# Start-up schedule: order of weight, table and product transfers on the sync queue, and order of the weight splits in the first step

A Trainium2 kernel in raw Bass, reviewed for correctness before it was run.

## The reference

~~~python
import numpy as np
import jax
import jax.numpy as jnp
def _softmax(x, axis=-1):
    return jax.nn.softmax(x, axis=axis)
def _gelu(x):
    return jax.nn.gelu(x, approximate=True)
def _silu(x):
    return jax.nn.silu(x)
def _sigmoid(x):
    return jax.nn.sigmoid(x)
def _layernorm(x, axis=-1, eps=1e-05):
    m = jnp.mean(x, axis=axis, keepdims=True)
    v = jnp.var(x, axis=axis, keepdims=True)
    return (x - m) / jnp.sqrt(v + eps)
def _scatter_add(tgt, idx, src, axis=0):
    return tgt.at[idx].add(src)
def _segment_sum(src, seg, n):
    return jax.ops.segment_sum(src, seg, n)
kernel_name = 'mk_dlrm_tower_d1_rec_r8_28e3a6'
def setup_inputs(seed: int=0):
    np.random.seed(seed)
    _w = jnp.asarray
    def _rec_inputs():
        import jax
        import jax.numpy as jnp
        _tk = jax.random.key(seed)
        dense_ctx = jax.random.normal(jax.random.fold_in(_tk, 190), (2048, 16), jnp.float32)
        ids = jnp.stack([jax.random.randint(jax.random.fold_in(_tk, 200 + f), (2048,), 0, v, jnp.int32) for f, v in enumerate([12500, 1250, 1000, 125000, 1250, 1250, 12500, 1000, 1000, 1000, 1250, 1250, 12500, 1000, 1250, 1250, 1250, 1250, 12500, 12500, 1250, 12500, 1250, 1250, 1250, 1250, 1000])], axis=1)
        tbl_0 = 0.05 * jax.random.normal(jax.random.fold_in(_tk, 500 + 0), (12500, 128), jnp.float32)
        tbl_1 = 0.05 * jax.random.normal(jax.random.fold_in(_tk, 500 + 1), (1250, 128), jnp.float32)
        tbl_2 = 0.05 * jax.random.normal(jax.random.fold_in(_tk, 500 + 2), (1000, 128), jnp.float32)
        tbl_3 = 0.05 * jax.random.normal(jax.random.fold_in(_tk, 500 + 3), (125000, 128), jnp.float32)
        tbl_4 = 0.05 * jax.random.normal(jax.random.fold_in(_tk, 500 + 4), (1250, 128), jnp.float32)
        tbl_5 = 0.05 * jax.random.normal(jax.random.fold_in(_tk, 500 + 5), (1250, 128), jnp.float32)
        tbl_6 = 0.05 * jax.random.normal(jax.random.fold_in(_tk, 500 + 6), (12500, 128), jnp.float32)
        tbl_7 = 0.05 * jax.random.normal(jax.random.fold_in(_tk, 500 + 7), (1000, 128), jnp.float32)
        tbl_8 = 0.05 * jax.random.normal(jax.random.fold_in(_tk, 500 + 8), (1000, 128), jnp.float32)
        tbl_9 = 0.05 * jax.random.normal(jax.random.fold_in(_tk, 500 + 9), (1000, 128), jnp.float32)
        tbl_10 = 0.05 * jax.random.normal(jax.random.fold_in(_tk, 500 + 10), (1250, 128), jnp.float32)
        tbl_11 = 0.05 * jax.random.normal(jax.random.fold_in(_tk, 500 + 11), (1250, 128), jnp.float32)
        tbl_12 = 0.05 * jax.random.normal(jax.random.fold_in(_tk, 500 + 12), (12500, 128), jnp.float32)
        tbl_13 = 0.05 * jax.random.normal(jax.random.fold_in(_tk, 500 + 13), (1000, 128), jnp.float32)
        tbl_14 = 0.05 * jax.random.normal(jax.random.fold_in(_tk, 500 + 14), (1250, 128), jnp.float32)
        tbl_15 = 0.05 * jax.random.normal(jax.random.fold_in(_tk, 500 + 15), (1250, 128), jnp.float32)
        tbl_16 = 0.05 * jax.random.normal(jax.random.fold_in(_tk, 500 + 16), (1250, 128), jnp.float32)
        tbl_17 = 0.05 * jax.random.normal(jax.random.fold_in(_tk, 500 + 17), (1250, 128), jnp.float32)
        tbl_18 = 0.05 * jax.random.normal(jax.random.fold_in(_tk, 500 + 18), (12500, 128), jnp.float32)
        tbl_19 = 0.05 * jax.random.normal(jax.random.fold_in(_tk, 500 + 19), (12500, 128), jnp.float32)
        tbl_20 = 0.05 * jax.random.normal(jax.random.fold_in(_tk, 500 + 20), (1250, 128), jnp.float32)
        tbl_21 = 0.05 * jax.random.normal(jax.random.fold_in(_tk, 500 + 21), (12500, 128), jnp.float32)
        tbl_22 = 0.05 * jax.random.normal(jax.random.fold_in(_tk, 500 + 22), (1250, 128), jnp.float32)
        tbl_23 = 0.05 * jax.random.normal(jax.random.fold_in(_tk, 500 + 23), (1250, 128), jnp.float32)
        tbl_24 = 0.05 * jax.random.normal(jax.random.fold_in(_tk, 500 + 24), (1250, 128), jnp.float32)
        tbl_25 = 0.05 * jax.random.normal(jax.random.fold_in(_tk, 500 + 25), (1250, 128), jnp.float32)
        tbl_26 = 0.05 * jax.random.normal(jax.random.fold_in(_tk, 500 + 26), (1000, 128), jnp.float32)
        _rk = jax.random.fold_in(_tk, 7)
        W_top1 = 0.0161733 * jax.random.normal(jax.random.fold_in(_tk, 801), (3823, 512), jnp.float32)
        W_top2 = 0.0441942 * jax.random.normal(jax.random.fold_in(_tk, 802), (512, 256), jnp.float32)
        W_top3 = 0.0625 * jax.random.normal(jax.random.fold_in(_tk, 803), (256, 1), jnp.float32)
        b_top1 = jnp.zeros((512,), jnp.float32)
        b_top2 = jnp.zeros((256,), jnp.float32)
        return (dense_ctx, ids, tbl_0, tbl_1, tbl_2, tbl_3, tbl_4, tbl_5, tbl_6, tbl_7, tbl_8, tbl_9, tbl_10, tbl_11, tbl_12, tbl_13, tbl_14, tbl_15, tbl_16, tbl_17, tbl_18, tbl_19, tbl_20, tbl_21, tbl_22, tbl_23, tbl_24, tbl_25, tbl_26, W_top1, b_top1, W_top2, b_top2, W_top3)
    dense_ctx, ids, tbl_0, tbl_1, tbl_2, tbl_3, tbl_4, tbl_5, tbl_6, tbl_7, tbl_8, tbl_9, tbl_10, tbl_11, tbl_12, tbl_13, tbl_14, tbl_15, tbl_16, tbl_17, tbl_18, tbl_19, tbl_20, tbl_21, tbl_22, tbl_23, tbl_24, tbl_25, tbl_26, W_top1, b_top1, W_top2, b_top2, W_top3 = _rec_inputs()
    def _L0_rec_setup():
        import jax, jax.numpy as jnp
        import numpy as np
        NUM_FEATURES = 27
        FEATURE_DIM = 128
        BATCH = 2048
        _TRIU_I, _TRIU_J = np.triu_indices(NUM_FEATURES, k=1)
        key = jax.random.key(seed)
        embeddings = jax.random.normal(key, (BATCH, NUM_FEATURES, FEATURE_DIM), dtype=jnp.float32)
        return {'embeddings': embeddings}
    _L0_rec_all = _L0_rec_setup()
    _L0_rec_in = {k: v for k, v in _L0_rec_all.items() if k in ()}
    del _L0_rec_all
    return {'dense_ctx': dense_ctx, 'ids': ids, 'tbl_0': tbl_0, 'tbl_1': tbl_1, 'tbl_2': tbl_2, 'tbl_3': tbl_3, 'tbl_4': tbl_4, 'tbl_5': tbl_5, 'tbl_6': tbl_6, 'tbl_7': tbl_7, 'tbl_8': tbl_8, 'tbl_9': tbl_9, 'tbl_10': tbl_10, 'tbl_11': tbl_11, 'tbl_12': tbl_12, 'tbl_13': tbl_13, 'tbl_14': tbl_14, 'tbl_15': tbl_15, 'tbl_16': tbl_16, 'tbl_17': tbl_17, 'tbl_18': tbl_18, 'tbl_19': tbl_19, 'tbl_20': tbl_20, 'tbl_21': tbl_21, 'tbl_22': tbl_22, 'tbl_23': tbl_23, 'tbl_24': tbl_24, 'tbl_25': tbl_25, 'tbl_26': tbl_26, 'W_top1': W_top1, 'b_top1': b_top1, 'W_top2': W_top2, 'b_top2': b_top2, 'W_top3': W_top3}
def reference(dense_ctx, ids, tbl_0, tbl_1, tbl_2, tbl_3, tbl_4, tbl_5, tbl_6, tbl_7, tbl_8, tbl_9, tbl_10, tbl_11, tbl_12, tbl_13, tbl_14, tbl_15, tbl_16, tbl_17, tbl_18, tbl_19, tbl_20, tbl_21, tbl_22, tbl_23, tbl_24, tbl_25, tbl_26, W_top1, b_top1, W_top2, b_top2, W_top3):
    import jax
    import jax.numpy as jnp
    def _L0_rec_ref(embeddings):
        import jax, jax.numpy as jnp
        import numpy as np
        NUM_FEATURES = 27
        FEATURE_DIM = 128
        BATCH = 2048
        _TRIU_I, _TRIU_J = np.triu_indices(NUM_FEATURES, k=1)
        B = embeddings.shape[0]
        interactions = jnp.einsum('bfd,bgd->bfg', embeddings, embeddings)
        flat_interactions = interactions[:, _TRIU_I, _TRIU_J]
        flat_embeddings = embeddings.reshape(B, -1)
        return jnp.concatenate([flat_embeddings, flat_interactions], axis=1)
    e = jnp.stack([tbl_0[ids[:, 0]], tbl_1[ids[:, 1]], tbl_2[ids[:, 2]], tbl_3[ids[:, 3]], tbl_4[ids[:, 4]], tbl_5[ids[:, 5]], tbl_6[ids[:, 6]], tbl_7[ids[:, 7]], tbl_8[ids[:, 8]], tbl_9[ids[:, 9]], tbl_10[ids[:, 10]], tbl_11[ids[:, 11]], tbl_12[ids[:, 12]], tbl_13[ids[:, 13]], tbl_14[ids[:, 14]], tbl_15[ids[:, 15]], tbl_16[ids[:, 16]], tbl_17[ids[:, 17]], tbl_18[ids[:, 18]], tbl_19[ids[:, 19]], tbl_20[ids[:, 20]], tbl_21[ids[:, 21]], tbl_22[ids[:, 22]], tbl_23[ids[:, 23]], tbl_24[ids[:, 24]], tbl_25[ids[:, 25]], tbl_26[ids[:, 26]]], axis=1)
    z = _L0_rec_ref(e)
    z = z.reshape(z.shape[0], -1)
    h = jnp.concatenate([z, dense_ctx], axis=1)
    h = jnp.maximum(h @ W_top1 + b_top1, 0.0)
    h = jnp.maximum(h @ W_top2 + b_top2, 0.0)
    y = h @ W_top3
    return y
_drawn_inputs = setup_inputs
def setup_inputs(seed=0):
    import zlib
    import numpy as np
    out = dict(_drawn_inputs(seed))
    spreads = {'b_top1': (0.0, 0.1), 'b_top2': (0.0, 0.1)}
    factors = {}
    for name, (base, spread) in spreads.items():
        noise = np.random.default_rng([zlib.crc32(name.encode()), seed]).standard_normal(out[name].shape)
        drawn = base * np.exp(spread * noise) if base else spread * noise
        out[name] = jnp.asarray(drawn.astype(out[name].dtype))
    for name, factor in factors.items():
        out[name] = (out[name] * factor).astype(out[name].dtype)
    return out
~~~

## The kernel before

This version passed the check below.

~~~python
from contextlib import ExitStack
import numpy as np
import concourse.bass as bass
from concourse import mybir
F32 = mybir.dt.float32
F32R = mybir.dt.float32r
I32 = mybir.dt.int32
ALU = mybir.AluOpType
ACT = mybir.ActivationFunctionType
P = 128
FEATURES = 27
DIM = 128
BATCH = 2048
DENSE = 16
H1 = 512
H2 = 256
TILES = BATCH // P
CHUNK = 4
CHUNKS = [list(range(max(s, 0), s + CHUNK)) for s in range(FEATURES % CHUNK - CHUNK, FEATURES, CHUNK)]
NQ = len(CHUNKS)
HIDDEN_BLOCKS = H1 // P
PROJECTED = 2
PLAIN = FEATURES - PROJECTED
WIDE = DIM + H1
GROUP = 4
DIST = (FEATURES - 1) // 2
RUNS = FEATURES - 1
PAIRS = FEATURES * (FEATURES - 1) // 2
HALF = PAIRS - DIST * RUNS
DENSE_AT = PAIRS
ONE_AT = DENSE_AT + DENSE
EXTRA_BLOCKS = -(-(ONE_AT + 1) // P)
EXTRAS = EXTRA_BLOCKS * P
EXTRA_BLOCK = PLAIN
PROJECTED_BLOCK = PLAIN + EXTRA_BLOCKS
K_BLOCKS = FEATURES + EXTRA_BLOCKS
W_PAIRS = K_BLOCKS // 2
W_ORDER = [0, 1, 2, W_PAIRS - 1, *range(3, W_PAIRS - 1)]
W_AHEAD = 6
BLOCK32 = 32
assert K_BLOCKS % 2 == 0 and PROJECTED_BLOCK == K_BLOCKS - 2 and PROJECTED == 2
ACT_LEAVE = 3
def multiplied_slots(q, n):
    return [s for s in CHUNKS[q] if s < PLAIN or n == 0]
def block_of(slot):
    return slot if slot < PLAIN else PROJECTED_BLOCK + slot - PLAIN
def pairs_loaded(q):
    return max(W_ORDER.index(block_of(s) // 2) for s in CHUNKS[q]) + 1
def feature_order(table_rows):
    last = sorted(range(FEATURES), key=lambda f: (table_rows[f], f))[:PROJECTED]
    return [f for f in range(FEATURES) if f not in last] + last
def extra_rows(order):
    flat = [(FEATURES + 1) * f + k for f in range(RUNS) for k in range(1, DIST + 1)]
    flat += [(FEATURES + 1) * f + DIST + 1 for f in range(HALF)]
    rows = []
    for v in flat:
        i, j = sorted(order[slot] for slot in divmod(v, FEATURES))
        rows.append(FEATURES * DIM + i * FEATURES - i * (i + 1) // 2 + j - i - 1)
    assert sorted(rows) == list(range(FEATURES * DIM, FEATURES * DIM + PAIRS))
    return rows
class Tile:
    def __init__(self, t, half, parity):
        self.t, self.half, self.parity = t, half, parity
    def chunks(self, q):
        return self.t * NQ + (q + 1)
    def bank(self, q):
        return (self.parity * NQ + q) % 2
def tile_of(t):
    return Tile(t, t // 2, t % 2)
def over_tiles(engine, body):
    body(tile_of(0), None, 0)
    body(tile_of(1), tile_of(0), 1)
    with engine.Fori(1, TILES // 2) as i:
        even = Tile(i * 2, i, 0)
        odd = Tile(i * 2 + 1, i, 1)
        body(even, Tile(i * 2 - 1, i - 1, 1), 2)
        body(odd, even, 3)
    body(None, tile_of(TILES - 1), TILES)
def build(nc, ids, dense, tables, order, w_blocks, w2, b2, w3, out):
    table_rows = tables[PLAIN].shape[0]
    parts = max(n for n in range(1, P + 1) if table_rows % n == 0)
    part_rows = table_rows // parts
    groups = PROJECTED * part_rows // GROUP
    assert tables[PLAIN + 1].shape[0] == table_rows and part_rows % GROUP == 0
    wide_tables = [nc.dram_tensor(f"wide_table{i}", (table_rows, WIDE), F32, kind="Internal").ap()
                   for i in range(PROJECTED)]
    with ExitStack() as ctx:
        def sb(name, shape, dt=F32):
            return ctx.enter_context(nc.sbuf_tensor(name, shape, dt))
        def pb(name):
            return ctx.enter_context(nc.psum_tensor(name, [P, 512], F32))
        def sem(name):
            return ctx.enter_context(nc.semaphore(name))
        w_hi = sb("w_hi", [P, K_BLOCKS, H1], F32R)
        align = 32
        area_at = -(-nc.sbuf_base // align) * align
        sb("w_area", [P, K_BLOCKS * H1 + align // 4])
        w_raw = nc.alloc_sbuf_tensor_at("w_raw", [P, K_BLOCKS, H1], F32, offset=area_at)
        w_lo = nc.alloc_sbuf_tensor_at("w_lo", [P, K_BLOCKS, H1], F32R, offset=area_at)
        w2_sb = sb("w2_sb", [P, HIDDEN_BLOCKS, H2])
        b2_sb = sb("b2_sb", [P, H2])
        w3_sb = sb("w3_sb", [P, H2])
        ident = sb("ident", [P, P])
        ids_sb = [sb(f"ids{b}", [P, FEATURES], I32) for b in range(2)]
        rows = sb("rows", [P, PLAIN, DIM])
        wide_rows = [sb(f"wide_rows{i}", [P, WIDE]) for i in range(PROJECTED)]
        embT = [sb(f"embT{b}", [P, P * FEATURES]) for b in range(2)]
        embT_v = [e[:, :].rearrange("d (s f) -> d s f", f=FEATURES) for e in embT]
        emb_hi = [sb(f"emb_hi{b}", [P, CHUNK * P], F32R) for b in range(2)]
        emb_lo = [sb(f"emb_lo{b}", [P, CHUNK * P], F32R) for b in range(2)]
        extra = [sb(f"extra{b}", [P, EXTRAS]) for b in range(2)]
        extra_hi = sb("extra_hi", [P, GROUP * P], F32R)
        extra_lo = sb("extra_lo", [P, GROUP * P], F32R)
        y = [sb(f"y{b}", [P, 1]) for b in range(2)]
        late = sb("late", [P, 2 * H1 + 2 * H2 + FEATURES * (BLOCK32 + FEATURES)])
        h1 = late[:, 0:H1]
        h1T = late[:, H1:2 * H1]
        h2 = late[:, 2 * H1:2 * H1 + H2]
        h2w = late[:, 2 * H1 + H2:2 * H1 + 2 * H2]
        prod32_at = 2 * H1 + 2 * H2
        prod_at = prod32_at + FEATURES * BLOCK32
        prod32 = late[:, prod32_at:prod_at].rearrange("p (g f) -> p g f", f=BLOCK32)
        prod = late[:, prod_at:prod_at + FEATURES * FEATURES]
        table_end = PROJECTED * part_rows * DIM
        table_raw = late[:parts, 0:table_end].rearrange("p (i r d) -> p i r d", i=PROJECTED, r=part_rows)
        leaving_more = sb("leaving_more", [P, 2 * H1])
        leaving = [half[:parts, k * H1:(k + 1) * H1]
                   for half in (late[:, table_end:table_end + 2 * H1], leaving_more) for k in range(2)]
        acc = [pb(f"acc{b}") for b in range(2)]
        trans = [pb(f"trans{b}") for b in range(2)]
        gram = ctx.enter_context(nc.psum_tensor("gram", [P, BLOCK32, BLOCK32], F32))
        misc = pb("misc")
        second = pb("second")
        project = [acc[1][:, :], second[:, :],
                   *(gram[:, g:g + BLOCK32 // 2, :].rearrange("p s g -> p (s g)") for g in (0, BLOCK32 // 2))]
        w_loaded = [sem(f"w_loaded{s}") for s in range(W_AHEAD)]
        small_loaded = sem("small_loaded")
        ids_loaded = [sem(f"ids_loaded{b}") for b in range(2)]
        dense_loaded = [sem(f"dense_loaded{b}") for b in range(2)]
        gathered = [sem(f"gathered{q}") for q in range(NQ)]
        stored = [sem(f"stored{b}") for b in range(2)]
        ident_zero = sem("ident_zero")
        ident_ready = sem("ident_ready")
        cleared = sem("cleared")
        gram_cleared = sem("gram_cleared")
        table_loaded = [sem(f"table_loaded{i}") for i in range(PROJECTED)]
        table_transposed = sem("table_transposed")
        table_hi_ready = sem("table_hi_ready")
        table_lo_ready = sem("table_lo_ready")
        table_projected = sem("table_projected")
        act_leaving = sem("act_leaving")
        dve_leaving = sem("dve_leaving")
        products_stored = sem("products_stored")
        embeddings_stored = sem("embeddings_stored")
        projection_summed = sem("projection_summed")
        acc_summed = sem("acc_summed")
        w_hi_ready = sem("w_hi_ready")
        w_lo_ready = sem("w_lo_ready")
        rows_free = sem("rows_free")
        transposed = sem("transposed")
        hi_ready = sem("hi_ready")
        lo_ready = sem("lo_ready")
        raw_ready = sem("raw_ready")
        multiplied = sem("multiplied")
        gram_ready = sem("gram_ready")
        prod32_ready = sem("prod32_ready")
        prod_ready = sem("prod_ready")
        extra_ready = sem("extra_ready")
        extra_transposed = sem("extra_transposed")
        extra_hi_ready = sem("extra_hi_ready")
        extra_lo_ready = sem("extra_lo_ready")
        acc_ready = sem("acc_ready")
        h1_ready = sem("h1_ready")
        h1_transposed = sem("h1_transposed")
        h1T_ready = sem("h1T_ready")
        second_ready = sem("second_ready")
        h2_ready = sem("h2_ready")
        y_ready = sem("y_ready")
        def by_block(tile):
            return tile[:, :].rearrange("d (k n) -> d k n", n=P)[:, :, :parts]
        def first_step(split_weights, split_table, products_leave, split_chunk):
            assert groups == 4
            split_weights(0)
            split_weights(1)
            split_chunk(0)
            split_table(0)
            split_weights(2)
            split_weights(3)
            split_chunk(1)
            split_table(1)
            products_leave(0)
            split_weights(4)
            split_weights(5)
            split_chunk(2)
            split_table(2)
            products_leave(1)
            split_weights(6)
            split_weights(7)
            split_chunk(3)
            split_table(3)
            products_leave(2)
            split_weights(8)
            split_weights(9)
            split_chunk(4)
            products_leave(3)
            split_weights(10)
            split_weights(11)
            split_chunk(5)
            split_weights(12)
            split_weights(13)
            split_chunk(6)
            split_weights(14)
        block = ctx.enter_context(nc.Block())
        @block.sync
        def _(sp):
            def load_ids(t, row, parity):
                sp.dma_start(ids_sb[parity][:, :], ids[row, :]).then_inc(ids_loaded[parity], 16)
            load_ids(0, bass.ds(0, P), 0)
            load_ids(1, bass.ds(P, P), 1)
            def load_table(i):
                sp.dma_start(table_raw[:, i], tables[PLAIN + i].rearrange("(p r) d -> p r d", r=part_rows)
                             ).then_inc(table_loaded[i], 16)
            for at, pair in enumerate(W_ORDER):
                if at >= W_AHEAD:
                    sp.wait_ge(w_lo_ready, at - W_AHEAD + 1)
                sp.dma_start(w_raw[:, 2 * pair:2 * pair + 2, :],
                             w_blocks[2 * pair:2 * pair + 2].rearrange("k p n -> p k n")
                             ).then_inc(w_loaded[at % W_AHEAD], 16)
                if at < PROJECTED:
                    load_table(at)
                if at == W_AHEAD:
                    for i in range(PROJECTED):
                        sp.wait_ge(table_loaded[i], 16)
                        sp.dma_start(wide_tables[i].rearrange("(p r) c -> p r c", r=part_rows)[:, :, 0:DIM],
                                     table_raw[:, i]).then_inc(embeddings_stored, 16)
            sp.dma_start(w2_sb[:, :, :], w2.rearrange("(k p) n -> p k n", p=P)).then_inc(small_loaded, 16)
            sp.dma_start(b2_sb[:, :], b2.partition_broadcast(P)).then_inc(small_loaded, 16)
            sp.dma_start(w3_sb[:, :], w3.partition_broadcast(P)).then_inc(small_loaded, 16)
            def step(tile, prev, n):
                if tile is not None:
                    if n >= 2:
                        sp.wait_ge(transposed, tile.t * NQ - NQ)
                        load_ids(tile.t, bass.ds(tile.t * P, P), tile.parity)
                        sp.wait_ge(extra_transposed, tile.t - 1)
                    else:
                        sp.wait_ge(cleared, 4)
                    sp.dma_start(extra[tile.parity][:, DENSE_AT:ONE_AT],
                                 dense[bass.ds(tile.t * P, P), :]).then_inc(dense_loaded[tile.parity], 16)
                if prev is not None and n >= 2:
                    store(Tile(prev.t - 1, prev.half if prev.parity else prev.half - 1, 1 - prev.parity))
            def store(done):
                sp.wait_ge(y_ready, done.t + 1)
                sp.dma_start(out[bass.ds(done.t * P, P), :], y[done.parity][:, :]).then_inc(
                    stored[done.parity], 16)
            over_tiles(sp, step)
            store(tile_of(TILES - 1))
            for b in range(2):
                sp.wait_ge(stored[b], 16 * (TILES // 2))
        @block.gpsimd
        def _(pool):
            nc.gpsimd.memset(ident[:, :], 0.0).then_inc(ident_zero, 1)
            pool.wait_ge(ident_zero, 1)
            nc.gpsimd.affine_select(out=ident[:, :], in_=ident[:, :], compare_op=ALU.not_equal, fill=1.0,
                                    base=0, pattern=[[-1, P]], channel_multiplier=1).then_inc(ident_ready, 1)
            def step(tile, prev, n):
                if tile is None:
                    return
                pool.wait_ge(ids_loaded[tile.parity], tile.half * 16 + 16)
                for q, slots in enumerate(CHUNKS):
                    if n >= 1:
                        pool.wait_ge(transposed, tile.chunks(q) - NQ)
                    pool.sem_inc(rows_free, 1)
                    for slot in slots:
                        if slot == PLAIN and n == 1:
                            pool.wait_ge(embeddings_stored, 16 * PROJECTED)
                            pool.wait_ge(products_stored, 16 * PROJECTED * part_rows)
                        elif slot == PLAIN and n >= 2:
                            pool.wait_ge(acc_summed, tile.t)
                            pool.sem_inc(rows_free, 1)
                        if slot < PLAIN:
                            to, table = rows[:, slot, :], tables[slot]
                        elif n == 0:
                            to, table = wide_rows[slot - PLAIN][:, 0:DIM], tables[slot]
                        else:
                            to, table = wide_rows[slot - PLAIN][:, :], wide_tables[slot - PLAIN]
                        nc.gpsimd.indirect_dma_start(
                            to, None, table,
                            bass.IndirectOffsetOnAxis(ap=ids_sb[tile.parity][:, order[slot]:order[slot] + 1], axis=0),
                        ).then_inc(gathered[q], 16)
            over_tiles(pool, step)
        @block.scalar
        def _(act):
            def split_weights(at):
                k = 2 * W_ORDER[at]
                act.wait_ge(w_loaded[at % W_AHEAD], 16 * (at // W_AHEAD + 1))
                nc.scalar.copy(w_hi[:, k:k + 2, :], w_raw[:, k:k + 2, :]).then_inc(w_hi_ready, 1)
            def table_hi(g):
                act.wait_ge(table_transposed, g + 1)
                if g >= 1:
                    act.wait_ge(table_projected, g)
                nc.scalar.copy(by_block(extra_hi), by_block(misc)).then_inc(table_hi_ready, 1)
            def products_leave(g):
                act.wait_ge(table_projected, g + 1)
                if g >= 1:
                    act.wait_ge(products_stored, 16 * GROUP * g)
                for k in range(ACT_LEAVE):
                    nc.scalar.copy(leaving[k], project[k][:parts, :]).then_inc(act_leaving, 1)
                act.wait_ge(act_leaving, ACT_LEAVE * (g + 1))
                act.wait_ge(dve_leaving, (GROUP - ACT_LEAVE) * (g + 1))
                i, r0 = divmod(g * GROUP, part_rows)
                for k in range(GROUP):
                    dst = wide_tables[i].rearrange("(p r) c -> p r c", r=part_rows)[:, r0 + k, DIM:]
                    act.dma_start(dst, leaving[k]).then_inc(products_stored, 16)
            def embedding_hi(tile, q, n):
                width = len(multiplied_slots(q, n)) * P
                b = tile.bank(q)
                act.wait_ge(transposed, tile.chunks(q))
                if n >= 1 or q >= 2:
                    act.wait_ge(multiplied, tile.chunks(q) - 2)
                nc.scalar.copy(emb_hi[b][:, :width], trans[b][:, :width]).then_inc(hi_ready, 1)
            def compact_products(prev, n):
                act.wait_ge(prod32_ready, prev.t + 1)
                if n >= 2:
                    act.wait_ge(extra_ready, prev.t * 2)
                nc.scalar.copy(prod.rearrange("p (g f) -> p g f", f=FEATURES),
                               prod32[:, :, 0:FEATURES]).then_inc(prod_ready, 1)
            def extras_hi(prev, n):
                act.wait_ge(extra_transposed, prev.t + 1)
                if n >= 2:
                    act.wait_ge(acc_ready, prev.t)
                nc.scalar.copy(extra_hi[:, :EXTRAS], misc[:, :EXTRAS]).then_inc(extra_hi_ready, 1)
            def relu1(prev, n):
                act.wait_ge(acc_summed, prev.t + 1)
                nc.scalar.activation(h1, h1, ACT.Relu).then_inc(h1_ready, 1)
            def copy_h1T(prev, n):
                act.wait_ge(h1_transposed, prev.t + 1)
                if n >= 2:
                    act.wait_ge(second_ready, prev.t)
                nc.scalar.copy(h1T, misc[:, :]).then_inc(h1T_ready, 1)
            def step(tile, prev, n):
                if n == 0:
                    first_step(split_weights, table_hi, products_leave, lambda q: embedding_hi(tile, q, n))
                    return
                before = {1: compact_products, 2: extras_hi, 3: relu1, 4: copy_h1T}
                for q in range(NQ):
                    if prev is not None and q in before:
                        before[q](prev, n)
                    if tile is not None:
                        embedding_hi(tile, q, n)
            over_tiles(act, step)
        @block.vector
        def _(dve):
            for b in range(2):
                nc.vector.memset(extra[b][:, ONE_AT:], 0.0).then_inc(cleared, 1)
            dve.wait_ge(cleared, 2)
            for b in range(2):
                nc.vector.memset(extra[b][:, ONE_AT:ONE_AT + 1], 1.0).then_inc(cleared, 1)
            def split_weights(at):
                k = 2 * W_ORDER[at]
                dve.wait_ge(w_hi_ready, at + 1)
                nc.vector.tensor_tensor(w_lo[:, k:k + 2, :], w_raw[:, k:k + 2, :],
                                        w_hi[:, k:k + 2, :].bitcast(F32), ALU.subtract).then_inc(w_lo_ready, 1)
            def table_lo(g):
                dve.wait_ge(table_hi_ready, g + 1)
                nc.vector.tensor_tensor(by_block(extra_lo), by_block(misc), by_block(extra_hi).bitcast(F32),
                                        ALU.subtract).then_inc(table_lo_ready, 1)
            def products_leave(g):
                dve.wait_ge(table_projected, g + 1)
                if g >= 1:
                    dve.wait_ge(products_stored, 16 * GROUP * g)
                for k in range(ACT_LEAVE, GROUP):
                    nc.vector.tensor_copy(leaving[k], project[k][:parts, :]).then_inc(dve_leaving, 1)
                if g == groups - 1:
                    dve.wait_ge(dve_leaving, (GROUP - ACT_LEAVE) * groups)
                    dve.wait_ge(act_leaving, ACT_LEAVE * groups)
                    nc.vector.memset(gram[:, :, :], 0.0).then_inc(gram_cleared, 1)
            def embedding_lo(tile, q, n):
                count = len(CHUNKS[q])
                b = tile.bank(q)
                width = len(multiplied_slots(q, n)) * P
                dve.wait_ge(hi_ready, tile.chunks(q))
                nc.vector.tensor_tensor(emb_lo[b][:, :width], trans[b][:, :width],
                                        emb_hi[b][:, :width].bitcast(F32), ALU.subtract).then_inc(lo_ready, 1)
                if q == 0 and n >= 2:
                    dve.wait_ge(gram_ready, tile.t - 1)
                f0 = CHUNKS[q][0]
                nc.vector.tensor_copy(
                    embT_v[tile.parity][:, :, f0:f0 + count],
                    trans[b][:, :count * P].rearrange("d (f s) -> d s f", f=count)).then_inc(raw_ready, 1)
            def products_by_sample(prev, n):
                dve.wait_ge(gram_ready, prev.t + 1)
                if n == 1:
                    dve.wait_ge(embeddings_stored, 16 * PROJECTED)
                    dve.wait_ge(products_stored, 16 * PROJECTED * part_rows)
                else:
                    dve.wait_ge(prod_ready, prev.t)
                nc.vector.transpose(prod32,
                                    gram[:, :, 0:FEATURES].rearrange("p s g -> p g s")).then_inc(prod32_ready, 1)
            def extras(prev, n):
                dve.wait_ge(prod_ready, prev.t + 1)
                if n >= 3:
                    dve.wait_ge(extra_transposed, prev.t - 1)
                runs = prod[:, 0:RUNS * (FEATURES + 1)].rearrange("p (f k) -> p f k", k=FEATURES + 1)
                nc.vector.tensor_copy(extra[prev.parity][:, 0:RUNS * DIST].rearrange("p (f k) -> p f k", k=DIST),
                                      runs[:, :, 1:DIST + 1]).then_inc(extra_ready, 1)
                nc.vector.tensor_copy(extra[prev.parity][:, RUNS * DIST:PAIRS],
                                      runs[:, 0:HALF, DIST + 1]).then_inc(extra_ready, 1)
            def extras_lo(prev, n):
                dve.wait_ge(extra_hi_ready, prev.t + 1)
                nc.vector.tensor_tensor(extra_lo[:, :EXTRAS], misc[:, :EXTRAS], extra_hi[:, :EXTRAS].bitcast(F32),
                                        ALU.subtract).then_inc(extra_lo_ready, 1)
            def sum_projections(prev, n):
                if n == 1:
                    return
                dve.wait_ge(gathered[NQ - 1], prev.t * (16 * len(CHUNKS[-1])) + 16 * len(CHUNKS[-1]))
                nc.vector.tensor_tensor(wide_rows[0][:, DIM:], wide_rows[0][:, DIM:], wide_rows[1][:, DIM:],
                                        ALU.add).then_inc(projection_summed, 1)
            def sum_first_layer(prev, n):
                dve.wait_ge(acc_ready, prev.t + 1)
                if n == 1:
                    nc.vector.tensor_copy(h1, acc[prev.parity][:, :]).then_inc(acc_summed, 1)
                    return
                dve.wait_ge(projection_summed, prev.t)
                dve.wait_ge(h1_transposed, prev.t)
                nc.vector.tensor_tensor(h1, acc[prev.parity][:, :], wide_rows[0][:, DIM:],
                                        ALU.add).then_inc(acc_summed, 1)
            def last_layers(prev, n):
                if n == 1:
                    dve.wait_ge(small_loaded, 48)
                dve.wait_ge(second_ready, prev.t + 1)
                if n >= 2:
                    dve.wait_ge(y_ready, prev.t)
                nc.vector.tensor_tensor(h2, second[:, :H2], b2_sb[:, :], ALU.add).then_inc(h2_ready, 1)
                dve.wait_ge(h2_ready, prev.t + 1)
                if n >= 3:
                    dve.wait_ge(stored[prev.parity], prev.half * 16)
                nc.vector.scalar_tensor_tensor(out=h2w, in0=h2, scalar=0.0, in1=w3_sb[:, :],
                                               op0=ALU.max, op1=ALU.mult,
                                               accum_out=y[prev.parity][:, :]).then_inc(y_ready, 1)
            def step(tile, prev, n):
                if n == 0:
                    first_step(split_weights, table_lo, products_leave, lambda q: embedding_lo(tile, q, n))
                    return
                before = {1: [products_by_sample, extras], 2: [extras_lo, sum_projections],
                          3: [sum_first_layer], 5: [last_layers]}
                for q in range(NQ):
                    if prev is not None:
                        for work in before.get(q, []):
                            work(prev, n)
                    if tile is not None:
                        embedding_lo(tile, q, n)
            over_tiles(dve, step)
        @block.tensor
        def _(pe):
            pe.wait_ge(ident_ready, 1)
            def transpose_rows(tile, q, n):
                pe.wait_ge(gathered[q], tile.t * (16 * len(CHUNKS[q])) + 16 * len(CHUNKS[q]))
                if n >= 1 or q >= 2:
                    pe.wait_ge(raw_ready, tile.chunks(q) - 2)
                for a, slot in enumerate(CHUNKS[q]):
                    gathered_rows = rows[:, slot, :] if slot < PLAIN else wide_rows[slot - PLAIN][:, 0:DIM]
                    last = nc.tensor.transpose(trans[tile.bank(q)][:, a * P:(a + 1) * P], gathered_rows, ident[:, :])
                last.then_inc(transposed, 1)
            def three_passes(into, hi, lo, k, first, final):
                nc.tensor.matmul(into, hi, w_hi[:, k, :], start=first, stop=False)
                nc.tensor.matmul(into, hi, w_lo[:, k, :], start=False, stop=False)
                return nc.tensor.matmul(into, lo, w_hi[:, k, :], start=False, stop=final)
            def transpose_table(g):
                i, r0 = divmod(g * GROUP, part_rows)
                pe.wait_ge(table_loaded[i], 16)
                if g >= 1:
                    pe.wait_ge(table_lo_ready, g)
                for k in range(GROUP):
                    last = nc.tensor.transpose(misc[:, k * P:k * P + parts], table_raw[:, i, r0 + k, :],
                                               ident[:parts, :parts])
                last.then_inc(table_transposed, 1)
            def project_table(g):
                if g == 0:
                    pe.wait_ge(w_lo_ready, W_ORDER.index(PROJECTED_BLOCK // 2) + 1)
                else:
                    pe.wait_ge(act_leaving, ACT_LEAVE * g)
                    pe.wait_ge(dve_leaving, (GROUP - ACT_LEAVE) * g)
                pe.wait_ge(table_lo_ready, g + 1)
                for k in range(GROUP):
                    part = slice(k * P, k * P + parts)
                    last = three_passes(project[k][:parts, :], extra_hi[:, part], extra_lo[:, part],
                                        PROJECTED_BLOCK + g * GROUP // part_rows, True, True)
                last.then_inc(table_projected, 1)
            def multiply_rows(tile, q, n):
                if n == 0:
                    pe.wait_ge(w_lo_ready, pairs_loaded(q))
                if q == 0 and n == 1:
                    pe.wait_ge(act_leaving, ACT_LEAVE * groups)
                if q == 0 and n >= 2:
                    pe.wait_ge(acc_summed, tile.t - 1)
                pe.wait_ge(lo_ready, tile.chunks(q))
                for a, slot in enumerate(multiplied_slots(q, n)):
                    part = slice(a * P, (a + 1) * P)
                    last = three_passes(acc[tile.parity][:, :], emb_hi[tile.bank(q)][:, part],
                                        emb_lo[tile.bank(q)][:, part], block_of(slot), slot == 0, False)
                last.then_inc(multiplied, 1)
            def products(prev, n):
                pe.wait_ge(raw_ready, prev.t * NQ + NQ)
                if n == 1:
                    pe.wait_ge(gram_cleared, 1)
                else:
                    pe.wait_ge(prod32_ready, prev.t)
                for s in range(BLOCK32):
                    for c in range(P // BLOCK32):
                        e = embT_v[prev.parity][:, BLOCK32 * c + s, :]
                        last = nc.tensor.matmul(gram[BLOCK32 * c:BLOCK32 * c + FEATURES, s, 0:FEATURES],
                                                e, e, start=True, stop=True)
                last.then_inc(gram_ready, 1)
            def transpose_extras(prev, n):
                if n <= 2:
                    pe.wait_ge(cleared, 4)
                pe.wait_ge(extra_ready, prev.t * 2 + 2)
                pe.wait_ge(dense_loaded[prev.parity], prev.half * 16 + 16)
                if n >= 2:
                    pe.wait_ge(h1T_ready, prev.t)
                for x in range(EXTRA_BLOCKS):
                    part = slice(x * P, (x + 1) * P)
                    last = nc.tensor.transpose(misc[:, part], extra[prev.parity][:, part], ident[:, :])
                last.then_inc(extra_transposed, 1)
            def multiply_extras(prev, n):
                if n == 1:
                    pe.wait_ge(w_lo_ready, W_PAIRS)
                pe.wait_ge(extra_lo_ready, prev.t + 1)
                for x in range(EXTRA_BLOCKS):
                    part = slice(x * P, (x + 1) * P)
                    last = three_passes(acc[prev.parity][:, :], extra_hi[:, part], extra_lo[:, part],
                                        EXTRA_BLOCK + x, False, x == EXTRA_BLOCKS - 1)
                last.then_inc(acc_ready, 1)
            def transpose_h1(prev, n):
                pe.wait_ge(h1_ready, prev.t + 1)
                for x in range(HIDDEN_BLOCKS):
                    part = slice(x * P, (x + 1) * P)
                    last = nc.tensor.transpose(misc[:, part], h1[:, part], ident[:, :])
                last.then_inc(h1_transposed, 1)
            def second_layer(prev, n):
                if n == 1:
                    pe.wait_ge(small_loaded, 48)
                else:
                    pe.wait_ge(h2_ready, prev.t)
                pe.wait_ge(h1T_ready, prev.t + 1)
                for x in range(HIDDEN_BLOCKS):
                    last = nc.tensor.matmul(second[:, :H2], h1T[:, x * P:(x + 1) * P], w2_sb[:, x, :],
                                            start=x == 0, stop=x == HIDDEN_BLOCKS - 1)
                last.then_inc(second_ready, 1)
            def step(tile, prev, n):
                if n == 0:
                    for q in range(NQ - 1):
                        transpose_rows(tile, q, n)
                        if q < groups:
                            transpose_table(q)
                        multiply_rows(tile, q, n)
                        if q < groups:
                            project_table(q)
                    transpose_rows(tile, NQ - 1, n)
                    return
                if tile is not None and n != 1:
                    transpose_rows(tile, 0, n)
                if prev is not None:
                    products(prev, n)
                    if n == 1:
                        transpose_rows(tile, 0, n)
                    multiply_rows(prev, NQ - 1, n - 1)
                if tile is not None:
                    transpose_rows(tile, 1, n)
                after = {0: transpose_extras, 1: multiply_extras, 2: transpose_h1, 3: second_layer}
                for q in range(NQ - 1):
                    if tile is not None:
                        multiply_rows(tile, q, n)
                    if prev is not None and q in after:
                        after[q](prev, n)
                    if tile is not None and q + 2 < NQ:
                        transpose_rows(tile, q + 2, n)
            over_tiles(pe, step)
def kernel(**inputs):
    import concourse.bacc as bacc
    from concourse.bass_utils import run_bass_kernel_spmd
    order = feature_order([inputs[f"tbl_{f}"].shape[0] for f in range(FEATURES)])
    w1 = np.asarray(inputs["W_top1"])
    bias_row = np.asarray(inputs["b_top1"])[None, :]
    dense_at = FEATURES * DIM + PAIRS
    w_slots = [w1[f * DIM:(f + 1) * DIM] for f in order]
    w_extra = [w1[np.array(extra_rows(order))], w1[dense_at:dense_at + DENSE], bias_row,
               np.zeros((EXTRAS - ONE_AT - 1, H1), w1.dtype)]
    w_blocks = np.concatenate([*w_slots[:PLAIN], *w_extra, *w_slots[PLAIN:]])
    arrays = {
        "ids": inputs["ids"],
        "dense": inputs["dense_ctx"],
        **{f"table{f}": inputs[f"tbl_{f}"] for f in range(FEATURES)},
        "w_blocks": w_blocks.reshape(K_BLOCKS, P, H1),
        "w2": inputs["W_top2"],
        "b2": inputs["b_top2"],
        "w3": np.asarray(inputs["W_top3"]).reshape(H2),
    }
    arrays = {name: np.ascontiguousarray(a) for name, a in arrays.items()}
    nc = bacc.Bacc("TRN2", target_bir_lowering=False, num_devices=1)
    ap = {name: nc.dram_tensor(name, a.shape, mybir.dt.from_np(a.dtype), kind="ExternalInput").ap()
          for name, a in arrays.items()}
    out = nc.dram_tensor("out", (BATCH, 1), F32, kind="ExternalOutput").ap()
    build(nc, ap["ids"], ap["dense"], [ap[f"table{f}"] for f in order], order,
          ap["w_blocks"], ap["w2"], ap["b2"], ap["w3"], out)
    r = run_bass_kernel_spmd(nc, [arrays], core_ids=[0])
    return r.results[0]["out"]
~~~

## The change

The change reorders the prologue so that the first embedding gathers are not held up by table loads, and so that weight pairs are split earlier, just ahead of the chunk that multiplies them. The sync engine loads three weight pairs, waits for the first gathered chunk, and then interleaves the remaining weight pairs, the two table loads and the embedding stores. The stores of the projected table rows move from the scalar engine's queue to the sync queue, so the scalar engine no longer stalls on the vector engine's copies before it issues them. The arithmetic and the steady-state loop stay as they were.

~~~diff
--- before.py
+++ after.py
@@ -185,55 +185,78 @@
             split_chunk(0)
             split_table(0)
             split_weights(2)
             split_weights(3)
+            split_weights(4)
             split_chunk(1)
             split_table(1)
+            split_weights(5)
+            split_weights(6)
             products_leave(0)
-            split_weights(4)
-            split_weights(5)
             split_chunk(2)
             split_table(2)
+            split_weights(7)
+            split_weights(8)
             products_leave(1)
-            split_weights(6)
-            split_weights(7)
             split_chunk(3)
             split_table(3)
+            split_weights(9)
+            split_weights(10)
             products_leave(2)
-            split_weights(8)
-            split_weights(9)
             split_chunk(4)
+            split_weights(11)
+            split_weights(12)
             products_leave(3)
-            split_weights(10)
-            split_weights(11)
             split_chunk(5)
-            split_weights(12)
             split_weights(13)
+            split_weights(14)
             split_chunk(6)
-            split_weights(14)
         block = ctx.enter_context(nc.Block())
         @block.sync
         def _(sp):
             def load_ids(t, row, parity):
                 sp.dma_start(ids_sb[parity][:, :], ids[row, :]).then_inc(ids_loaded[parity], 16)
             load_ids(0, bass.ds(0, P), 0)
             load_ids(1, bass.ds(P, P), 1)
+            def load_weights(at):
+                k = 2 * W_ORDER[at]
+                if at >= W_AHEAD:
+                    sp.wait_ge(w_lo_ready, at - W_AHEAD + 1)
+                sp.dma_start(w_raw[:, k:k + 2, :], w_blocks[k:k + 2].rearrange("k p n -> p k n")
+                             ).then_inc(w_loaded[at % W_AHEAD], 16)
             def load_table(i):
                 sp.dma_start(table_raw[:, i], tables[PLAIN + i].rearrange("(p r) d -> p r d", r=part_rows)
                              ).then_inc(table_loaded[i], 16)
-            for at, pair in enumerate(W_ORDER):
-                if at >= W_AHEAD:
-                    sp.wait_ge(w_lo_ready, at - W_AHEAD + 1)
-                sp.dma_start(w_raw[:, 2 * pair:2 * pair + 2, :],
-                             w_blocks[2 * pair:2 * pair + 2].rearrange("k p n -> p k n")
-                             ).then_inc(w_loaded[at % W_AHEAD], 16)
-                if at < PROJECTED:
-                    load_table(at)
-                if at == W_AHEAD:
-                    for i in range(PROJECTED):
-                        sp.wait_ge(table_loaded[i], 16)
-                        sp.dma_start(wide_tables[i].rearrange("(p r) c -> p r c", r=part_rows)[:, :, 0:DIM],
-                                     table_raw[:, i]).then_inc(embeddings_stored, 16)
+            def store_embeddings(i):
+                sp.wait_ge(table_loaded[i], 16)
+                sp.dma_start(wide_tables[i].rearrange("(p r) c -> p r c", r=part_rows)[:, :, 0:DIM],
+                             table_raw[:, i]).then_inc(embeddings_stored, 16)
+            def store_products(g):
+                sp.wait_ge(act_leaving, ACT_LEAVE * (g + 1))
+                sp.wait_ge(dve_leaving, (GROUP - ACT_LEAVE) * (g + 1))
+                i, r0 = divmod(g * GROUP, part_rows)
+                for k in range(GROUP):
+                    dst = wide_tables[i].rearrange("(p r) c -> p r c", r=part_rows)[:, r0 + k, DIM:]
+                    sp.dma_start(dst, leaving[k]).then_inc(products_stored, 16)
+            for at in range(3):
+                load_weights(at)
+            sp.wait_ge(gathered[0], 16 * len(CHUNKS[0]))
+            load_table(0)
+            load_weights(3)
+            load_weights(4)
+            load_table(1)
+            for at in range(5, 11):
+                load_weights(at)
+            store_embeddings(0)
+            store_embeddings(1)
+            load_weights(11)
+            store_products(0)
+            load_weights(12)
+            load_weights(13)
+            store_products(1)
+            load_weights(14)
+            store_products(2)
+            store_products(3)
             sp.dma_start(w2_sb[:, :, :], w2.rearrange("(k p) n -> p k n", p=P)).then_inc(small_loaded, 16)
             sp.dma_start(b2_sb[:, :], b2.partition_broadcast(P)).then_inc(small_loaded, 16)
             sp.dma_start(w3_sb[:, :], w3.partition_broadcast(P)).then_inc(small_loaded, 16)
             def step(tile, prev, n):
@@ -304,14 +327,8 @@
                 if g >= 1:
                     act.wait_ge(products_stored, 16 * GROUP * g)
                 for k in range(ACT_LEAVE):
                     nc.scalar.copy(leaving[k], project[k][:parts, :]).then_inc(act_leaving, 1)
-                act.wait_ge(act_leaving, ACT_LEAVE * (g + 1))
-                act.wait_ge(dve_leaving, (GROUP - ACT_LEAVE) * (g + 1))
-                i, r0 = divmod(g * GROUP, part_rows)
-                for k in range(GROUP):
-                    dst = wide_tables[i].rearrange("(p r) c -> p r c", r=part_rows)[:, r0 + k, DIM:]
-                    act.dma_start(dst, leaving[k]).then_inc(products_stored, 16)
             def embedding_hi(tile, q, n):
                 width = len(multiplied_slots(q, n)) * P
                 b = tile.bank(q)
                 act.wait_ge(transposed, tile.chunks(q))
~~~

## The check

The check is the build for the chip, then a run in the instruction-level simulator with its race detector on. The run must end, and the outputs must be finite and agree with the reference within bounds. The ways it can end:

A. it passes
B. a data race: two accesses to the same memory (SBUF, PSUM or DRAM) that nothing orders, a PSUM bank conflict among them
C. a semaphore race: a wait that different increments can meet, or an increment or clear that is not ordered with a wait and can change what the wait sees
D. deadlock or hang: instructions wait on each other for ever, whether the build finds the cycle, the simulator stops, or the run times out
E. NaN or inf turns up in an output or on the way
F. wrong values: finite, but they differ from the reference by more than the check allows
G. a read of memory that was never written or still holds another tile's data, or an access out of bounds
H. the build refuses the kernel: no space, an operand or instruction that the hardware rules do not allow, or a check of the builder such as low-precision accumulation
I. the chip stops the program with an error

## The review, before the run

The constants are NQ = 7, W_PAIRS = 15, W_AHEAD = 6, parts = 125, part_rows = 8 and groups = 4. `W_ORDER` is 0, 1, 2, 14, 3 … 13.

**Deadlock (largest risk).** The sync engine now interleaves several kinds of waits in one in-order stream.
- `sp.wait_ge(gathered[0], 16 * len(CHUNKS[0]))` needs 48. Three gathers supply it, and they depend only on `ids_loaded[0]`, issued earlier. Safe.
- Loads 6 to 10 wait for `w_lo_ready` 1 to 5. Splits 2 to 4 follow only chunk 0 and table 0, which need `load_table(0)`, already issued. Safe.
- Load 11 needs `w_lo_ready` 6, which is split 5. It follows chunk 1 and table 1, and those need `project_table(0)`, gated by `w_lo_ready` 4. Safe.
- `store_products(0)` needs `act_leaving` 3 and `dve_leaving` 1. Before `products_leave(0)` come splits 5 and 6, whose loads precede this store. Safe.
- Load 12 needs 7. Load 13 needs 8 (split 7), which comes after `products_leave(0)` and before `products_leave(1)`. Safe.
- `products_leave(1)` needs `products_stored` 64, from `store_products(0)`. `products_leave(2)` needs 128, from `store_products(1)`, which follows load 13.
- `products_leave(3)` needs 192, from `store_products(2)`. That store follows load 14, which needs 9 (split 8, before `products_leave(1)`). No cycle.
- Splits 11 and 12 now precede `products_leave(3)`. They need loads 11 and 12, both issued before `store_products(1)`. Splits 13 and 14 need loads 13 and 14. Safe.

**TensorE gates.** `pairs_loaded(q)` is 2, 5, 7, 9, 11, 13, 14. The new list finishes splits 0–1 before chunk 0 and 0–4 before chunk 1. Splits 5–6 come before chunk 2, 7–8 before chunk 3, 9–10 before chunk 4 and 11–12 before chunk 5. Each multiply's count is met without a later stage. `project_table(g)` needs `act_leaving` 3g and `dve_leaving` g, and `products_leave(g-1)` precedes chunk g+1 on both engines.

**Semaphore counts.** The splits stay ascending, so counts on `w_hi_ready` and `w_lo_ready` still name the right pair. A reused `w_loaded[at % W_AHEAD]` increments only after the load's wait `w_lo_ready, at - W_AHEAD + 1`, which follows ACT's wait on the earlier use. All fifteen loads are issued once. `products_stored` reaches 16 × 16 = 256, the value Pool and DVE await, and `embeddings_stored` reaches 32.

**The new `gathered[0]` wait.** Tile 1's gathers may raise it before the sync engine looks. They are issued only after `transposed` ≥ 1, which follows TensorE's own wait for 48. Only the first three gathers can therefore supply 48. DVE's wait on `gathered[NQ - 1]` already coexists with later increments in the same way.

**The `leaving` buffers.** ACT and DVE write them, and the sync queue reads them after both `act_leaving` and `dve_leaving`. Rewriting waits for `products_stored, 16 * GROUP * g`. Group g cannot be stored until both engines have passed that wait, so its increments cannot fill the count. The removed ACT waits protected only the DMA, and the same waits now precede it on the sync engine.

**Reuse of `late`.** DVE waits for 32 and 256 before writing `prod32`. ACT's write to `prod`, which overlaps `leaving[0]` and `leaving[1]`, waits for `prod32_ready`. `h1` and `h1T` come later in the same chain.

**PSUM.** Projections use `acc[1]`, `second` and both gram banks. TensorE rewrites them after both leaving counts. The gram memset waits for `act_leaving` 12, and `multiply_rows` on tile 1 waits for 12. None of this used the removed waits. Per the Trainium skill's "PSUM — Partial Sum Buffer", collisions are by bank and quadrant; ACT and DVE copy out of different banks.

**DRAM.** Embedding and product stores cover disjoint columns, and the gathers from `wide_tables` wait for both counts.

**Numerics, shapes and space.** Operands, allocations and accumulation order are unchanged.

The place deserving least trust is the sync stream from `load_weights(11)` to `store_products(3)`, where one misplaced wait would close a cycle. The counts above close it.

A 0.93, B 0.02, C 0.015, D 0.02, E 0.002, F 0.003, G 0.004, H 0.005, I 0.001.

Forecast: A

## The result

The version passed the check.

## Which parts matter

Each of these was run through the same check:

- the change without its part at lines 223 to 235 (from `for at, pair in enumerate(W_ORDER):`) of the kernel before: deadlocked ("DeadlockException: Deadlock detected! / simulate(): machine quiescent with 14 timeline(s) still parked — deadlock: /   core 0 I-1215: parked on SemWait { wait: SyncWait { sync_type: semaphore, id: 130, ant_name: Some("act_leaving"), wait_mode: sem_ge_imm, wait_value: Some(6), wait_reg: None }, receive_overhead_ns: 12 }")
- the change without its part at lines 308 to 313 (from `act.wait_ge(act_leaving, ACT_LEAVE * (g + 1))`) of the kernel before: failed with a data race ("RaceCondition: Single-core race (core 0) / WRITE(wide_table0) without proper synchronization with prior op WRITE(wide_table0) that updates products_stored to 16, but this WRITE only waited on products_stored >= 0. Both are SDMA packets (numbered per (queue, engine) ring, over the whole run, in the order their producers registered them): prior is packets on HWDGE queue of SP (qSPDynamicHW) engines 0,1,2,3,4 (#18 on engine 0); current is packets on HWDGE queue of Activation (qActDynamicHW) engines 0,1,2,3,4 (#0 on engine 0): different DMA queues, and nothi")

## Why

The change moves the product stores from ACT's queue to the sync queue and reorders the prologue. The version passed the simulator run with its race detector on. Two runs with a part left out show that the two halves of the move belong together.

**One issuer for the product stores.** ACT's block with `act.dma_start(dst, leaving[k]).then_inc(products_stored, 16)` is gone, and `store_products` issues the same sixteen DMAs once. With ACT's block kept, the run failed with a race on `wide_table0`. The prior write was on SP's queue, the current one on Activation's, and the later write "only waited on products_stored >= 0". That fits the code: for g = 0 both issuers wait for the same `act_leaving` 3 and `dve_leaving` 1, and nothing orders them with each other.

**The stores must exist.** With the old weight loop kept in place of the new sync code, the run deadlocked, and the tool shows a wait on `act_leaving` for 6.
- By the code, that waiter is TensorE in `project_table(2)`, at `pe.wait_ge(act_leaving, ACT_LEAVE * g)`.
- ACT has raised the count to 3 in `products_leave(0)`. It then does chunk 2, table 2 and splits 7 and 8, and stops in `products_leave(1)` at `act.wait_ge(products_stored, 16 * GROUP * g)` for 64.
- No engine stores products in that version, so this is a missing producer, not two waits in the wrong order. The message prints only the `act_leaving` wait; the rest is read from the code.

**Order inside the sync stream.** `store_products(g)` must follow every load whose split stands before `products_leave(g)`. The highest such splits for g = 0 to 3 are 6, 8, 10 and 12. Loads 6, 8 and 10 are issued before any product store, and load 12 before `store_products(1)`. The load waits are looser: the largest, for load 14, needs `w_lo_ready` 9, which is split 8, and split 8 stands before `products_leave(1)`. Moving `load_weights(12)` after `store_products(3)` would close a cycle. Sync would wait for `act_leaving` 12, while ACT stood earlier, at split 12, waiting for that load (not run).

**`leaving` reuse.** The store waits for `act_leaving` 3(g+1) and `dve_leaving` g+1, so all four slices are written. In `products_leave(g)` ACT and DVE rewrite them only after `products_stored` 64g. Group g cannot be stored until both engines have passed that wait, so its increments cannot fill the count. Dropping the `dve_leaving` wait would let the DMA read `leaving[3]` before DVE writes it (not run).

**ACT's removed waits.** Nothing after them relied on ACT having seen `dve_leaving`. DVE's gram memset waits for both counts itself, `multiply_rows` for tile 1 waits for `act_leaving` 12, and DVE waits for `products_stored` 256 before writing `prod32`.

**`gathered[0]` and the splits.** The 48 comes from three gathers that need from sync only `load_ids(0, ...)`, issued earlier. Tile 1's gathers on that semaphore wait for `transposed` 1, which TensorE raises after its own wait for 48. The splits stay ascending, so each count still names the right pair.

**Not settled.** No run left out the `gathered[0]` wait or the new split order alone, so neither is shown to be needed for correctness. No timing is shown, so the gain in speed is open.

## On a chip

The simulator pass leaves speed open: no time is shown for the new prologue. On completion order, the DMA page of the Trainium skill says that only a semaphore's full count proves data has landed; the code waits for full totals (48, 64g, 256) that, as traced above, later increments cannot fill, so nothing shown points to trouble, but no chip run is shown.

## The review in hindsight

The forecast was right. The deciding step was the deadlock trace: it set the waits of the new order against the positions of their producers, for example "`products_leave(1)` needs `products_stored` 64, from `store_products(0)`". The run without the new sync code shows that this dependence is real: without the stores the kernel stops.

The step "The removed ACT waits protected only the DMA, and the same waits now precede it on the sync engine" was also sound.

One remark was looser than the code. It named the stretch from `load_weights(11)` as one where "one misplaced wait would close a cycle". Loads 11 to 14 need at most `w_lo_ready` 9, reached before `products_leave(1)`, so their own waits have slack, and moving load 14 behind `store_products(3)` would close no cycle, since split 14 stands after `products_leave(3)` (not run). The tight rule is that each store must follow the loads of the splits ahead of its `products_leave`. The review checked this outright for `store_products(0)` and, through splits 11 and 12, for `store_products(3)`; the verdict did not depend on the remark.

## What to carry to other kernels

When a DMA moves from one engine's queue to another's, check that its old issue is removed and its new one is reached: here keeping both raced, and having neither deadlocked. Then check that the new queue carries the waits for every writer of the source buffer, and that nothing else leaned on the old engine having made them. In the new in-order stream, list for each wait what its producer must first receive from that same stream, and confirm that it is issued earlier.
